# Rescheduling the first FFN preparation unit (centring on the scalar engine, row maximum on the vector engine) in the last attention step

A Trainium2 kernel in raw Bass, reviewed for correctness before it was run.

## The reference

~~~python
import numpy as np
import jax
import jax.numpy as jnp
def _softmax(x, axis=-1):
    return jax.nn.softmax(x, axis=axis)
def _gelu(x):
    return jax.nn.gelu(x, approximate=True)
def _silu(x):
    return jax.nn.silu(x)
def _sigmoid(x):
    return jax.nn.sigmoid(x)
def _layernorm(x, axis=-1, eps=1e-05):
    m = jnp.mean(x, axis=axis, keepdims=True)
    v = jnp.var(x, axis=axis, keepdims=True)
    return (x - m) / jnp.sqrt(v + eps)
def _scatter_add(tgt, idx, src, axis=0):
    return tgt.at[idx].add(src)
def _segment_sum(src, seg, n):
    return jax.ops.segment_sum(src, seg, n)
kernel_name = 'mk_flamingo_gated_d1_seqx_r4_1e1a6c'
def setup_inputs(seed: int=0):
    np.random.seed(seed)
    _w = jnp.asarray
    def _rec_inputs():
        import jax
        import jax.numpy as jnp
        _rk = jax.random.key(seed)
        x = -0.000125 + 0.9999 * jax.random.normal(jax.random.fold_in(_rk, 1), (8, 256, 512), jnp.float32)
        _lenS = 256 - jax.random.randint(jax.random.fold_in(_rk, 7), (8,), 0, max(1, 256 // 4) + 1, jnp.int32)
        _lenS2 = 256 - jax.random.randint(jax.random.fold_in(_rk, 8), (8,), 0, max(1, 256 // 4) + 1, jnp.int32)
        _ctx_2048P = jax.random.normal(jax.random.fold_in(_rk, 11), (8, 16, 512), jnp.float32)
        _ctx_2048c = jax.random.dirichlet(jax.random.fold_in(_rk, 511), 0.3 * jnp.ones((16,), jnp.float32), (8, 256))
        _ctx_2048t = jnp.einsum('bsk,bkd->bsd', _ctx_2048c, _ctx_2048P)
        _ctx_2048t = _ctx_2048t * jax.lax.rsqrt(jnp.mean(jnp.square(_ctx_2048t)) + 1e-12) * 0.953939
        ctx_2048 = -1.52775e-05 + 0.999936 * (_ctx_2048t + 0.3 * jax.random.normal(jax.random.fold_in(_rk, 611), (8, 256, 512), jnp.float32))
        _g = jax.random.normal(jax.random.fold_in(_rk, 9001), (2, 1), jnp.float32)
        _g = jnp.sign(_g) * jnp.maximum(jnp.abs(_g), 1.0) + (_g == 0) * 1.0
        g_xattn = _g[0]
        g_ffn = _g[1]
        return (x, ctx_2048, g_xattn, g_ffn)
    x, ctx_2048, g_xattn, g_ffn = _rec_inputs()
    def _L0_xattn_setup():
        import jax, jax.numpy as jnp
        import numpy as np
        B, DIM1, DIM2, LATENT, T = (16, 256, 256, 128, 512)
        LN_EPS = 1e-05
        key = jax.random.key(seed)
        ks = jax.random.split(key, 8)
        def xavier(k, shape):
            fan_out, fan_in = shape
            std = float(np.sqrt(2.0 / (fan_in + fan_out)))
            return jax.random.normal(k, shape, dtype=jnp.float32) * std
        return {'input1': jax.random.normal(ks[0], (B, DIM1, T), dtype=jnp.float32), 'input2': jax.random.normal(ks[1], (B, DIM2, T), dtype=jnp.float32), 'theta_w': xavier(ks[2], (LATENT, DIM2)), 'theta_b': jnp.zeros((LATENT,), jnp.float32), 'phi_w': xavier(ks[3], (LATENT, DIM1)), 'phi_b': jnp.zeros((LATENT,), jnp.float32), 'g_w': xavier(ks[4], (LATENT, DIM1)), 'g_b': jnp.zeros((LATENT,), jnp.float32), 'ln_gamma': jnp.ones((LATENT, T), jnp.float32), 'ln_beta': jnp.zeros((LATENT, T), jnp.float32), 'out_w': xavier(ks[5], (DIM2, LATENT)), 'out_b': jnp.zeros((DIM2,), jnp.float32)}
    _L0_xattn_all = _L0_xattn_setup()
    _L0_xattn_in = {k: v for k, v in _L0_xattn_all.items() if k in ('theta_w', 'theta_b', 'phi_w', 'phi_b', 'g_w', 'g_b', 'ln_gamma', 'ln_beta', 'out_w', 'out_b')}
    del _L0_xattn_all
    def _L0_ffn_setup():
        import jax, jax.numpy as jnp
        import numpy as np
        N_EMBD = 512
        D_FF = 4 * N_EMBD
        BATCH, SEQ = (4, 512)
        EPS = 1e-05
        def rmsnorm(x):
            return x * jax.lax.rsqrt(jnp.mean(x * x, axis=-1, keepdims=True) + 1e-06)
        def activation_quant(x):
            scale = 127.0 / jnp.clip(jnp.max(jnp.abs(x), axis=-1, keepdims=True), EPS, None)
            return jnp.clip(jnp.round(x * scale), -128, 127) / scale
        def weight_quant(w):
            scale = 1.0 / jnp.clip(jnp.mean(jnp.abs(w)), EPS, None)
            return jnp.clip(jnp.round(w * scale), -1, 1) / scale
        def bitlinear(x, w):
            xn = rmsnorm(x)
            xq = xn + jax.lax.stop_gradient(activation_quant(xn) - xn)
            wq = w + jax.lax.stop_gradient(weight_quant(w) - w)
            return jnp.einsum('bsi,oi->bso', xq, wq)
        key = jax.random.key(seed)
        k0, k1, k2, k3 = jax.random.split(key, 4)
        x = jax.random.normal(k0, (BATCH, SEQ, N_EMBD), dtype=jnp.float32)
        s_in = 1.0 / np.sqrt(N_EMBD)
        s_ff = 1.0 / np.sqrt(D_FF)
        w1 = jax.random.normal(k1, (D_FF, N_EMBD), dtype=jnp.float32) * s_in
        w2 = jax.random.normal(k2, (D_FF, N_EMBD), dtype=jnp.float32) * s_in
        w3 = jax.random.normal(k3, (N_EMBD, D_FF), dtype=jnp.float32) * s_ff
        return {'x': x, 'w1': w1, 'w2': w2, 'w3': w3}
    _L0_ffn_all = _L0_ffn_setup()
    _L0_ffn_in = {k: v for k, v in _L0_ffn_all.items() if k in ('w1', 'w2', 'w3')}
    del _L0_ffn_all
    return {'x': x, 'ctx_2048': ctx_2048, 'g_xattn': g_xattn, 'g_ffn': g_ffn, 'L0_xattn_theta_w': _L0_xattn_in['theta_w'], 'L0_xattn_theta_b': _L0_xattn_in['theta_b'], 'L0_xattn_phi_w': _L0_xattn_in['phi_w'], 'L0_xattn_phi_b': _L0_xattn_in['phi_b'], 'L0_xattn_g_w': _L0_xattn_in['g_w'], 'L0_xattn_g_b': _L0_xattn_in['g_b'], 'L0_xattn_ln_gamma': _L0_xattn_in['ln_gamma'], 'L0_xattn_ln_beta': _L0_xattn_in['ln_beta'], 'L0_xattn_out_w': _L0_xattn_in['out_w'], 'L0_xattn_out_b': _L0_xattn_in['out_b'], 'L0_ffn_w1': _L0_ffn_in['w1'], 'L0_ffn_w2': _L0_ffn_in['w2'], 'L0_ffn_w3': _L0_ffn_in['w3']}
def reference(x, ctx_2048, g_xattn, g_ffn, L0_xattn_theta_w, L0_xattn_theta_b, L0_xattn_phi_w, L0_xattn_phi_b, L0_xattn_g_w, L0_xattn_g_b, L0_xattn_ln_gamma, L0_xattn_ln_beta, L0_xattn_out_w, L0_xattn_out_b, L0_ffn_w1, L0_ffn_w2, L0_ffn_w3):
    import jax
    import jax.numpy as jnp
    def _L0_xattn_ref(input1, input2, theta_w, theta_b, phi_w, phi_b, g_w, g_b, ln_gamma, ln_beta, out_w, out_b):
        import jax, jax.numpy as jnp
        import numpy as np
        B, DIM1, DIM2, LATENT, T = (16, 256, 256, 128, 512)
        LN_EPS = 1e-05
        theta_x = jnp.einsum('ld,bdt->btl', theta_w, input2) + theta_b
        phi_x = jnp.einsum('ld,bdt->blt', phi_w, input1) + phi_b[:, None]
        scores = jnp.einsum('btl,bls->bts', theta_x, phi_x)
        p = jax.nn.softmax(scores, axis=-1)
        g_x = jnp.einsum('ld,bdt->btl', g_w, input1) + g_b
        t_x = jnp.einsum('bts,bsl->blt', p, g_x)
        mu = jnp.mean(t_x, axis=(1, 2), keepdims=True)
        var = jnp.var(t_x, axis=(1, 2), keepdims=True)
        h = (t_x - mu) * jax.lax.rsqrt(var + LN_EPS) * ln_gamma + ln_beta
        h = jax.nn.relu(h)
        w_t = jnp.einsum('ol,blt->bot', out_w, h) + out_b[None, :, None]
        return w_t + input2
    def _L0_ffn_ref(x, w1, w2, w3):
        import jax, jax.numpy as jnp
        import numpy as np
        N_EMBD = 512
        D_FF = 4 * N_EMBD
        BATCH, SEQ = (4, 512)
        EPS = 1e-05
        def rmsnorm(x):
            return x * jax.lax.rsqrt(jnp.mean(x * x, axis=-1, keepdims=True) + 1e-06)
        def activation_quant(x):
            scale = 127.0 / jnp.clip(jnp.max(jnp.abs(x), axis=-1, keepdims=True), EPS, None)
            return jnp.clip(jnp.round(x * scale), -128, 127) / scale
        def weight_quant(w):
            scale = 1.0 / jnp.clip(jnp.mean(jnp.abs(w)), EPS, None)
            return jnp.clip(jnp.round(w * scale), -1, 1) / scale
        def bitlinear(x, w):
            xn = rmsnorm(x)
            xq = xn + jax.lax.stop_gradient(activation_quant(xn) - xn)
            wq = w + jax.lax.stop_gradient(weight_quant(w) - w)
            return jnp.einsum('bsi,oi->bso', xq, wq)
        h = jax.nn.silu(bitlinear(x, w1)) * bitlinear(x, w2)
        return bitlinear(h, w3)
    x = x + jnp.tanh(g_xattn[0]) * _L0_xattn_ref(_layernorm(x, axis=-1), ctx_2048, L0_xattn_theta_w, L0_xattn_theta_b, L0_xattn_phi_w, L0_xattn_phi_b, L0_xattn_g_w, L0_xattn_g_b, L0_xattn_ln_gamma, L0_xattn_ln_beta, L0_xattn_out_w, L0_xattn_out_b)
    x = x + jnp.tanh(g_ffn[0]) * _L0_ffn_ref(_layernorm(x, axis=-1), L0_ffn_w1, L0_ffn_w2, L0_ffn_w3)
    return x
_drawn_inputs = setup_inputs
def setup_inputs(seed=0):
    import zlib
    import numpy as np
    out = dict(_drawn_inputs(seed))
    spreads = {'L0_xattn_theta_b': (0.0, 0.1),
     'L0_xattn_phi_b': (0.0, 0.1),
     'L0_xattn_g_b': (0.0, 0.1),
     'L0_xattn_ln_gamma': (1.0, 0.2),
     'L0_xattn_ln_beta': (0.0, 0.1),
     'L0_xattn_out_b': (0.0, 0.1)}
    factors = {}
    for name, (base, spread) in spreads.items():
        noise = np.random.default_rng([zlib.crc32(name.encode()), seed]).standard_normal(out[name].shape)
        drawn = base * np.exp(spread * noise) if base else spread * noise
        out[name] = jnp.asarray(drawn.astype(out[name].dtype))
    for name, factor in factors.items():
        out[name] = (out[name] * factor).astype(out[name].dtype)
    return out
~~~

## The kernel before

This version passed the check below.

Parts that the change does not touch are left out, as marked.

~~~python
from contextlib import ExitStack
import concourse.bass as bass
from concourse import mybir
F32 = mybir.dt.float32
BF16 = mybir.dt.bfloat16
F32R = mybir.dt.float32r
ALU = mybir.AluOpType
ACT = mybir.ActivationFunctionType
AX_X = mybir.AxisListType.X
P = 128
ROUND = 1.5 * 2.0 ** 23
LN_EPS = 1e-5
RMS_EPS = 1e-6
QUANT_EPS = 1e-5
QMAX = 127.0
class Tally:
    def __init__(self, sem):
        self.sem, self.n = sem, 0
    def inc(self, ins):
        ins.then_inc(self.sem, 1)
        self.n += 1
    def wait(self, eng):
        eng.wait_ge(self.sem, self.n)
def gated_cross_attention_bitffn(nc, x, ctx_in, pack_a, pack_b, pack_c, w1t, w2t, w3t, out):
    B, D, T = x.shape
    L = pack_b.shape[1] // 4
    FF = w1t.shape[1]
    DH = D // P
    TC = T // P
    NT = B * DH
    NU = NT // 2
    KI = T // P
    KF = FF // P
    FC = FF // 512
    WCOLS = KI * FF
    WCH = WCOLS // 4
    WP = WCOLS // 8
    HF = FF // 2
# ... lines 39 to 44 left out
    with ExitStack() as ctx:
        def sb(name, shape, dt=F32):
            return ctx.enter_context(nc.sbuf_tensor(name, shape, dt))
        def ps(name, shape, dt=F32):
            return ctx.enter_context(nc.psum_tensor(name, shape, dt))
        def sem(name):
            return ctx.enter_context(nc.semaphore(name))
# ... lines 52 to 277 left out
        def _(pool):
            G = nc.gpsimd
# ... lines 280 to 370 left out
                link.wait(pool)
                link.inc(G.tensor_scalar(hsc[:, 7:8], hsc[:, 1:2], 1.0 / FF, RMS_EPS, ALU.mult, ALU.add))
                link.wait(pool)
                pool.wait_ge(sq_done, 2 * NT + 1)
                G.tensor_scalar(hsc[:, 2:3], ssq[:, 2:3], 1.0 / FF, hsc[:, 7:8], ALU.mult, ALU.add).then_inc(hms_ready, 1)
                pool.wait_ge(hms_ready, NT)
                pool.wait_ge(qs_ready, NT - 1)
                power(hsc[:, 3:4], hsc[:, 2:3]).then_inc(hr_ready, 1)
            def quant_h(t):
                if t < 2:
                    pool.wait_ge(pT_done, turn_no(B - 2 + t, TC))
                pool.wait_ge(qs_ready, t + 1)
                h = h_sb[t % 2]
                for half in range(2):
                    part = h[:, half * HF:(half + 1) * HF]
                    link.inc(G.tensor_scalar(part, part, hsc[:, 5:6], ROUND, ALU.mult, ALU.add))
                for half in range(2):
                    lo, hi = half * HF, (half + 1) * HF
                    if t >= 2:
                        pool.wait_ge(hT_loaded[t % 2][half], 16 * (t // 2))
                    pool.wait_ge(pool_chain, link.n - 1 + half)
                    G.tensor_scalar(hq[t % 2][:, lo:hi], h[:, lo:hi], -ROUND, 1.0, ALU.add, ALU.mult).then_inc(hq_ready, 1)
            x_root_first()
            gated_context(0)
            x_root(1)
            for i in range(1, B):
                normalise(i - 1, TC - 1 if i == 1 else TC)
                gated_context(i)
                if i + 1 < B:
                    x_root(i + 1)
                if i == 6:
                    prep_root(0)
                elif i == 7:
                    prep_quant(0)
                if 3 <= i <= 5:
                    rounds((i - 2) // 2, 4 * (i % 2), 4 * (i % 2) + 2)
                if i >= 2:
                    tx_root(i - 2)
                if i + 1 < B:
                    x_norm(i + 1)
                if i == 2:
                    rounds(0, 0, 4)
                elif 3 <= i <= 5:
                    rounds((i - 2) // 2, 4 * (i % 2) + 2, 4 * (i % 2) + 4)
                elif i == 7:
                    prep_root(1)
                    rounds(2, 0, 2)
            normalise(B - 1, 2)
            rounds(2, 2, 3)
            tx_root(B - 2)
            rounds(2, 3, 4)
            prep_quant(1)
            rounds(2, 4, 6)
            tx_root(B - 1)
            rounds(2, 6, 8)
            root_h(0)
            quant_h(0)
            prep_root(2)
            for t in range(2, NT):
                u = t // 2 + 1
                root_h(t - 1)
                quant_h(t - 1)
                if t % 2 == 0 and u < NU:
                    prep_quant(u)
                if t % 2 == 1 and u + 1 < NU:
                    prep_root(u + 1)
            root_last()
        @block.scalar
        def _(act):
            A = nc.scalar
            act.dma_start(pa[:, :], pack_a).then_inc(pa_loaded, 16)
            act.wait_ge(pa_loaded, 16)
            A.activation(tg[:, :], gates, ACT.Tanh).then_inc(gates_ready, 1)
            def weight_abs(k, p, n=2):
                act.wait_ge(w_loaded[k % 2][p // 2], 16 * (k // 2 + 1))
                at = k * WCOLS + p * WP
                column = p // 2 if k else {3: 3, 4: 4, 6: 5}[p]
                A.activation(wq[:, at:at + n * WP], piece(k, p, n), ACT.Abs, accum_out=wsum[:, k, column:column + 1])\
                    .then_inc(wabs_done, n)
            def weight_sign(k, p, n=2):
                act.wait_ge(wround_done, 8 * k + p + n)
                at = k * WCOLS + p * WP
                A.activation(wq[:, at:at + n * WP], piece(k, p, n), ACT.Sign, bias=neground[:, 0:1]).then_inc(wq_done, n)
            M, S = weight_abs, weight_sign
            weight_work = {
                0: (None,) * 3,
                1: ((M, 0, 3, 1), None, (M, 0, 4)),
                2: ((M, 0, 6), None, (M, 1, 0)),
                3: ((M, 1, 2), (M, 1, 4), (M, 1, 6)),
                4: ((S, 0, 0), (S, 0, 2), (S, 0, 4)),
                5: ((S, 0, 6), (M, 2, 0), (M, 2, 2)),
                6: ((M, 2, 4), (M, 2, 6), (S, 1, 0)),
                7: ((S, 1, 2), (S, 1, 4), (S, 1, 6)),
            }
            def slot(i, n):
                if weight_work[i][n] is not None:
                    step, *what = weight_work[i][n]
                    step(*what)
            def theta_high(i):
                act.wait_ge(proj_done, 3 * i + 1)
                A.activation(in_rows(i, th[:, 0]), b_th[:, :], ACT.Identity, bias=biases[:, 0:1]).then_inc(th_ready, 1)
            def phi_high(i):
                act.wait_ge(proj_done, 3 * i + 2)
                A.activation(ph[:, 0], b_ph[:, :], ACT.Identity, bias=biases[:, 1:2]).then_inc(ph_ready, 1)
            def g_copy(i):
                act.wait_ge(proj_done, 3 * i + 3)
                A.copy(gs[:, i % 2], b_g[:, :]).then_inc(g_ready, 1)
            def relu(i):
                act.wait_ge(hn_ready, i + 1)
                A.activation(hn[:, :], hn[:, :], ACT.Relu).then_inc(z_ready, 1)
            def p_copy(i, c):
                act.wait_ge(pT_done, turn_no(i, c) + 1)
                dst, src = turned_p(i, c), b_turn(i, c)[:, :]
                if by_blocks(i):
                    dst, src = dst.rearrange("s (m c) -> s c m", c=TC), src.rearrange("s (c m) -> s c m", c=TC)
                A.copy(dst, src).then_inc(pT_ready, 1)
            def exp(i, c):
                act.wait_ge(smax_ready, 4 * i + c + 1)
                A.activation(prob[:, i % 2, c], b_sc(i, c)[:, :], ACT.Exp, bias=nmax[:, c:c + 1],
                             accum_out=esum[:, c:c + 1]).then_inc(exp_done, 1)
            def normalise(i):
                act.wait_ge(rsum_ready, i + 1)
                for c in range(2 if by_blocks(i) else 2 if i else 3, TC):
                    at = prob[:, i % 2, c]
                    A.activation(at, at, ACT.Copy, scale=rsum[:, c:c + 1]).then_inc(pnorm_ready, 1)
            def center(u):
                act.wait_ge(fvar_ready, 2 * u + 2)
                if u >= 2:
                    act.wait_ge(xq_ready, u - 1)
                for k in range(2):
                    A.activation(y_sb[u % 2][:, k], x2[:, (2 * u + k) * T:(2 * u + k + 1) * T], ACT.Identity, scale=-1.0,
                                 bias=fmv_u[:, u % 2, k, 0:1]).then_inc(y_ready, 1)
            def silu(t, c):
                n, u, k = 4 * t + c, t // 2, t % 2
                if c == 0 and k == 0:
                    act.wait_ge(s12_ready, 4 * u + 4)
                if n >= 3:
                    act.wait_ge(hm_done, n - 2)
                act.wait_ge(up1_done, n + 1)
                A.activation(sil[n % 3], up_banks(n)[0][:, :], ACT.Silu, scale=s12[:, u % 2, 0, k:k + 1]).then_inc(sil_done, 1)
            def square(t, half):
                act.wait_ge(hm_done, 4 * t + 2 * half + 2)
                if half == 0 and t >= 1:
                    act.wait_ge(hms_ready, t)
                if (t, half) == (1, 1):
                    act.wait_ge(sq_done, 3)
                A.activation(junk, h_sb[t % 2][:, half * HF:(half + 1) * HF], ACT.Square,
                             accum_out=ssq[:, half:half + 1]).then_inc(sq_done, 1)
            def square_last(part):
                act.wait_ge(hm_done, 4 * (NT - 1) + 3 + part)
                lo = HF + part * 512
                A.activation(junk[:, lo - HF:lo - HF + 512], h_sb[1][:, lo:lo + 512], ACT.Square,
                             accum_out=ssq[:, 1 + part:2 + part]).then_inc(sq_done, 1)
            for i in range(B):
                theta_high(i)
                if i >= 3:
                    relu(i - 3)
                if i == 1 or by_blocks(i - 1):
                    normalise(i - 1)
                phi_high(i)
                slot(i, 0)
                slot(i, 1)
                g_copy(i)
                if i >= 1:
                    p_copy(i - 1, 0)
                    p_copy(i - 1, 1)
                if i >= 2:
                    slot(i, 2)
                exp(i, 0)
                whole = i >= 1 and not by_blocks(i - 1)
                if whole:
                    p_copy(i - 1, 2)
                exp(i, 1)
                if i == 1:
                    slot(i, 2)
                if whole:
                    p_copy(i - 1, 3)
                exp(i, 2)
                if i == B - 1:
                    relu(B - 3)
                    center(1)
                exp(i, 3)
                if i == B - 2:
                    center(0)
            normalise(B - 1)
            for c in range(TC):
                p_copy(B - 1, c)
            silu(0, 0)
            relu(B - 2)
            weight_sign(2, 0, 1)
            silu(0, 1)
            weight_sign(2, 1, 1)
            silu(0, 2)
            weight_sign(2, 2, 1)
            square(0, 0)
            silu(0, 3)
            center(2)
            silu(1, 0)
            weight_sign(2, 3, 1)
            square(0, 1)
            silu(1, 1)
            relu(B - 1)
            weight_sign(2, 4, 1)
            silu(1, 2)
            weight_sign(2, 5, 1)
            silu(1, 3)
            square(1, 0)
            weight_sign(2, 6, 1)
            silu(2, 0)
            square(1, 1)
            silu(2, 1)
            weight_sign(2, 7, 1)
            for t in range(2, NT):
                u = t // 2 + 2
                if t >= 3:
                    silu(t, 0)
                    silu(t, 1)
                square(t, 0)
                silu(t, 2)
                silu(t, 3)
                if t < NT - 1:
                    square(t, 1)
                else:
                    square_last(0)
                    square_last(1)
                if t % 2 == 1 and u < NU:
                    center(u)
            act.wait_ge(tail_a_ready, 1)
            act.wait_ge(hT_loaded[1][0], 16 * (NU - 1))
            A.activation(hq[1][:, 0:HF], h_sb[1][:, 0:HF], ACT.Identity, bias=neground[:, 0:1]).then_inc(tail_q_ready, 1)
            act.wait_ge(xo_ready, NT + 1)
            act.dma_start(out_v[:, NT - 1, T // 2:T], result(NT - 1)[:, T // 2:T]).then_inc(last_stored, 16)
        @block.vector
        def _(dve):
            V = nc.vector
            link = Tally(dve_chain)
            def x_tile(t):
                return x2[:, t * T:(t + 1) * T]
            def x_stats(b, o):
                if b == 0:
                    dve.wait_ge((xa_loaded, x_loaded[0])[o], 16)
                    link.inc(V.bn_stats(xst[:, o], x_tile(o)))
                    link.wait(dve)
                    V.bn_aggr(xmv[:, o], xst[:, o]).then_inc(xvar_ready, 1)
                    return
                if o == 0:
                    dve.wait_ge(x_loaded[b], 16)
                link.inc(V.bn_stats(xst[:, o], x_tile(2 * b + o)))
                if o == DH - 1:
                    link.wait(dve)
                    dve.wait_ge(xn_ready, 2 * b)
                    for k in range(DH):
                        V.bn_aggr(xmv[:, k], xst[:, k]).then_inc(xvar_ready, 1)
            def x_norm(b):
                dve.wait_ge(xvar_ready, 2 * b + 2)
                if b >= 1:
                    dve.wait_ge(xrstd_ready, b + 2)
                    dve.wait_ge(proj_done, 3 * b)
                for o in range(DH):
                    if b == 0:
                        dve.wait_ge(xrstd_ready, o + 1)
                    V.tensor_scalar(xn[:, o], x_tile(2 * b + o), xmv[:, o, 0:1], xrs[:, o:o + 1], ALU.subtract, ALU.mult)\
                        .then_inc(xn_ready, 1)
            def residual(b):
                for o in range(DH):
                    if b >= 2:
                        dve.wait_ge(xn_ready, 2 * b + 2)
                    dve.wait_ge(cb_made, 2 * b + o + 1)
                    V.tensor_tensor(x_tile(2 * b + o), c_sb[:, b % 2, o], x_tile(2 * b + o), ALU.add).then_inc(xc_made, 1)
            def low_part(i, dst, bank, column, high_ready, low_ready):
                dve.wait_ge(high_ready, i + 1)
                high, low = (in_rows(i, dst[:, part]) if dst is th else dst[:, part] for part in range(2))
                V.scalar_tensor_tensor(low, bank[:, :], biases[:, column:column + 1], high, ALU.add, ALU.subtract)\
                    .then_inc(low_ready, 1)
            def row_max(i, c):
                dve.wait_ge(sc_done, 4 * i + c + 1)
                V.tensor_reduce(nmax[:, c:c + 1], b_sc(i, c)[:, :], AX_X, ALU.max, negate=True).then_inc(smax_ready, 1)
            def sum_inverse(i):
                dve.wait_ge(exp_done, 4 * i + 4)
                if i >= 1:
                    dve.wait_ge(pnorm_ready, 4 * i)
                V.reciprocal(rsum[:, :], esum[:, :]).then_inc(rsum_ready, 1)
            def turn_blocks(i, k):
                if k == 0:
                    dve.wait_ge(pnorm_ready, 4 * i + 4)
                    if i >= 2:
                        dve.wait_ge(blocks_moved, 256 * (i - 1))
                V.transpose(blocks[:, :].rearrange("p (s k r c) -> p k c s r", s=4, k=2, c=TC)[:, k],
                            prob[:, i % 2, :, (2 + k) * P:(3 + k) * P].rearrange("p c (s r) -> p c s r", r=32))\
                    .then_inc(blocks_ready, 1)
            def tx_mean(i):
                dve.wait_ge(tx_done, i + 1)
                link.inc(V.bn_stats(tst[:, :], b_tx[:, :]))
                link.wait(dve)
                link.inc(V.bn_aggr(tmv[:, :], tst[:, :]))
                link.wait(dve)
                V.tensor_scalar(tsc[:, 0:1], tmv[:, 0:1], biases[:, 2:3], None, ALU.add).then_inc(lmean_ready, 1)
            def tx_dev(i):
                dve.wait_ge(mu_done, i + 1)
                dve.wait_ge(lmean_ready, i + 1)
                link.inc(V.tensor_scalar(tsc[:, 2:3], b_st[:, 0:1], tsc[:, 0:1], None, ALU.subtract))
                link.inc(V.tensor_scalar(tsc[:, 1:2], b_st[:, 0:1], -1.0, biases[:, 2:3], ALU.mult, ALU.add))
                dve.wait_ge(dve_chain, link.n - 1)
                V.tensor_scalar(tsc[:, 3:4], tsc[:, 2:3], tsc[:, 2:3], tmv[:, 1:2], ALU.mult, ALU.add).then_inc(dev_ready, 1)
            def tx_var(i):
                dve.wait_ge(var_done, i + 1)
                V.tensor_scalar(tsc[:, 4:5], b_st[:, 1:2], LN_EPS, None, ALU.add).then_inc(txvar_ready, 1)
            def tx_gamma(i):
                if i >= 1:
                    dve.wait_ge(out_done, 2 * i)
                link.wait(dve)
                V.scalar_tensor_tensor(hn[:, :], b_tx[:, :], tsc[:, 1:2], gam[:, :], ALU.add, ALU.mult).then_inc(gam_done, 1)
            def tx_norm(i):
                dve.wait_ge(txrstd_ready, i + 1)
                dve.wait_ge(gam_done, i + 1)
                V.scalar_tensor_tensor(hn[:, :], hn[:, :], tsc[:, 5:6], bet[:, :], ALU.mult, ALU.add).then_inc(hn_ready, 1)
            def add_out(i, o):
                dve.wait_ge(out_done, 2 * i + o + 1)
                dve.wait_ge(xc_made, 2 * i + o + 1)
                V.scalar_tensor_tensor(x_tile(2 * i + o), b_out(i, o)[:, :], tg[:, 0:1], x_tile(2 * i + o), ALU.mult, ALU.add)\
                    .then_inc(x2_ready, 1)
            def weight_abs(p):
                dve.wait_ge(w_loaded[0][p // 2], 16)
                link.inc(V.tensor_reduce(wsum[:, 0, p:p + 1], piece(0, p), AX_X, ALU.add, apply_absolute_value=True))
            def weight_part(k):
                dve.wait_ge(wabs_done, 8 * k + 5)
                link.wait(dve)
                V.tensor_reduce(wpart[:, :], wsum[:, k, 0:4 if k else 6], AX_X, ALU.add).then_inc(wpart_ready, 1)
            def weight_scale(k):
                dve.wait_ge(wtot_done, k + 1)
                link.inc(V.tensor_scalar(wmt[:, :], b_total[:, 4:5], 1.0 / WCOLS, QUANT_EPS, ALU.mult, ALU.max))
                link.wait(dve)
                if k >= 1:
                    dve.wait_ge(wround_done, 8 * k)
                V.reciprocal(winv[:, :], wmt[:, :]).then_inc(winv_ready, 1)
                link.inc(V.tensor_scalar(fk[:, k:k + 1], wmt[:, :], 1.0 / QMAX, tg[:, 1:2] if k == 2 else -1.0, ALU.mult, ALU.mult))
            def row_stats(u, k):
                dve.wait_ge(x2_ready, 2 * u + k + 1)
                link.inc(V.bn_stats(fst_u[:, u % 2, k], x_tile(2 * u + k)))
            def prep_mean(u):
                link.wait(dve)
                for k in range(2):
                    V.bn_aggr(fmv_u[:, u % 2, k], fst_u[:, u % 2, k]).then_inc(fvar_ready, 1)
            def prep_max(u, k):
                dve.wait_ge(y_ready, 2 * u + 1 + k)
                link.inc(V.tensor_reduce(fsc_u[:, u % 2, 6, k:k + 1], y_sb[u % 2][:, k], AX_X, ALU.max,
                                         apply_absolute_value=True))
            def prep_scale(u):
                fsc = fsc_u[:, u % 2]
                dve.wait_ge(fr_ready, u + 1)
                link.wait(dve)
                for k in range(2):
                    link.inc(V.tensor_scalar(fsc[:, 9, k:k + 1], fsc[:, 6, k:k + 1], fsc[:, 7, k:k + 1], QUANT_EPS,
                                             ALU.mult, ALU.max))
                link.wait(dve)
                link.inc(V.reciprocal(fsc[:, 10], fsc[:, 9]))
                link.wait(dve)
                for k in range(2):
                    V.tensor_scalar(fsc[:, 11, k:k + 1], fsc[:, 10, k:k + 1], QMAX, fsc[:, 7, k:k + 1], ALU.mult, ALU.mult)\
                        .then_inc(fqs_ready, 1)
                for w in range(2):
                    for k in range(2):
                        V.tensor_scalar(s12[:, u % 2, w, k:k + 1], fsc[:, 9, k:k + 1], fk[:, w:w + 1], None, ALU.mult)\
                            .then_inc(s12_ready, 1)
            def hmul(t, c):
                n, u, k = 4 * t + c, t // 2, t % 2
                dve.wait_ge(up2_done, n + 1)
                dve.wait_ge(sil_done, n + 1)
                if c == 0 and k == 0:
                    dve.wait_ge(s12_ready, 4 * u + 4)
                if c == 0 and t >= 2:
                    dve.wait_ge(hq_ready, 2 * (t - 1))
                V.scalar_tensor_tensor(h_sb[k][:, c * 512:(c + 1) * 512], up_banks(n)[1][:, :], s12[:, u % 2, 1, k:k + 1],
                                       sil[n % 3], ALU.mult, ALU.mult).then_inc(hm_done, 1)
            def absmax(t, half):
                dve.wait_ge(hm_done, 4 * t + 2 * half + 2)
                link.inc(V.tensor_reduce(m2[:, half:half + 1], h_sb[t % 2][:, half * HF:(half + 1) * HF], AX_X, ALU.max,
                                         apply_absolute_value=True))
            def absmax_last(part):
                dve.wait_ge(hm_done, 4 * (NT - 1) + 3 + part)
                lo = HF + part * 512
                link.inc(V.tensor_reduce(m2[:, 1 + part:2 + part], h_sb[1][:, lo:lo + 512], AX_X, ALU.max,
                                         apply_absolute_value=True))
                link.wait(dve)
                if part == 0:
                    link.inc(V.tensor_scalar(hsc[:, 8:9], m2[:, 0:1], m2[:, 1:2], None, ALU.max))
                else:
                    link.inc(V.tensor_scalar(hsc[:, 0:1], m2[:, 2:3], hsc[:, 8:9], None, ALU.max))
            def hidden_max(t):
                link.wait(dve)
                link.inc(V.tensor_scalar(hsc[:, 0:1], m2[:, 0:1], m2[:, 1:2], None, ALU.max))
            def hidden_scale(t):
                dve.wait_ge(hr_ready, t + 1)
                link.wait(dve)
                link.inc(V.tensor_scalar(hsc[:, 4:5], hsc[:, 0:1], hsc[:, 3:4], QUANT_EPS, ALU.mult, ALU.max))
                link.wait(dve)
                link.inc(V.reciprocal(hsc[:, 6:7], hsc[:, 4:5]))
                link.inc(V.tensor_scalar(dq[:, t % 4:t % 4 + 1], hsc[:, 4:5], fk[:, 2:3], None, ALU.mult))
                dve.wait_ge(dve_chain, link.n - 1)
                V.scalar_tensor_tensor(hsc[:, 5:6], hsc[:, 6:7], QMAX, hsc[:, 3:4], ALU.mult, ALU.mult).then_inc(qs_ready, 1)
            def down(t):
                dve.wait_ge(dn_done, t + 1)
                if 2 <= t < NT - 2:
                    dve.wait_ge(xo_free[t % 2], 16 * (t // 2))
                V.scalar_tensor_tensor(result(t), b_down(t)[:, :], dq[:, t % 4:t % 4 + 1], x_tile(t), ALU.mult, ALU.add)\
                    .then_inc(xo_ready, 1)
            def first_steps(i):
                if i == 1:
                    sum_inverse(0)
                x_stats(i + 1, 0)
                low_part(i, th, b_th, 0, th_ready, thl_ready)
                if i == 0:
                    low_part(0, ph, b_ph, 1, ph_ready, phl_ready)
                x_stats(i + 1, 1)
                if i == 1:
                    low_part(1, ph, b_ph, 1, ph_ready, phl_ready)
                    weight_abs(0)
                row_max(i, 0)
                if i == 0:
                    x_norm(1)
                else:
                    residual(1)
                row_max(i, 1)
                if i == 1:
                    weight_abs(1)
                row_max(i, 2)
                row_max(i, 3)
                if i == 0:
                    residual(0)
                else:
                    weight_abs(2)
            def third_step():
                dve.wait_ge(gates_ready, 1)
                dve.wait_ge(pc_loaded, 16)
                sum_inverse(1)
                tx_mean(0)
                x_stats(3, 0)
                low_part(2, th, b_th, 0, th_ready, thl_ready)
                turn_blocks(1, 0)
                turn_blocks(1, 1)
                low_part(2, ph, b_ph, 1, ph_ready, phl_ready)
                x_stats(3, 1)
                tx_dev(0)
                tx_gamma(0)
                weight_part(0)
                row_max(2, 0)
                tx_var(0)
                residual(2)
                row_max(2, 1)
                weight_scale(0)
                tx_norm(0)
                row_max(2, 2)
                row_max(2, 3)
            def later_step(i):
                weight = {4: 1, 7: 2}.get(i)
                sum_inverse(i - 1)
                if i + 1 < B:
                    x_stats(i + 1, 0)
                else:
                    prep_max(0, 0)
                    prep_max(0, 1)
                low_part(i, th, b_th, 0, th_ready, thl_ready)
                if by_blocks(i - 1):
                    turn_blocks(i - 1, 0)
                    turn_blocks(i - 1, 1)
                low_part(i, ph, b_ph, 1, ph_ready, phl_ready)
                if weight is not None:
                    weight_scale(weight)
                tx_mean(i - 2)
                add_out(i - 3, 0)
                if i + 1 < B:
                    x_stats(i + 1, 1)
                else:
                    prep_scale(0)
                tx_dev(i - 2)
                tx_gamma(i - 2)
                add_out(i - 3, 1)
                if i == 4:
                    row_stats(0, 0)
                elif i == 5:
                    row_stats(0, 1)
                    prep_mean(0)
                elif i == 6:
                    row_stats(1, 0)
                elif i == 7:
                    row_stats(1, 1)
                    prep_mean(1)
                row_max(i, 0)
                tx_var(i - 2)
                residual(i)
                row_max(i, 1)
                tx_norm(i - 2)
                row_max(i, 2)
                row_max(i, 3)
                if i in (3, 6):
                    weight_part({3: 1, 6: 2}[i])
            for o in range(DH):
                x_stats(0, o)
            x_norm(0)
            for i in range(B):
                if i < 2:
                    first_steps(i)
                elif i == 2:
                    third_step()
                else:
                    later_step(i)
            sum_inverse(B - 1)
            tx_mean(B - 2)
            add_out(B - 3, 0)
            tx_dev(B - 2)
            tx_gamma(B - 2)
            add_out(B - 3, 1)
            tx_var(B - 2)
            prep_max(1, 0)
            prep_max(1, 1)
            tx_norm(B - 2)
            prep_scale(1)
            hmul(0, 0)
            tx_mean(B - 1)
            row_stats(2, 0)
            row_stats(2, 1)
            prep_mean(2)
            hmul(0, 1)
            add_out(B - 2, 0)
            tx_dev(B - 1)
            hmul(0, 2)
            add_out(B - 2, 1)
            tx_gamma(B - 1)
            tx_var(B - 1)
            absmax(0, 0)
            hmul(0, 3)
            tx_norm(B - 1)
            hmul(1, 0)
            absmax(0, 1)
            hidden_max(0)
            hmul(1, 1)
            hidden_scale(0)
            prep_max(2, 0)
            hmul(1, 2)
            prep_max(2, 1)
            absmax(1, 0)
            hmul(1, 3)
            add_out(B - 1, 0)
            add_out(B - 1, 1)
            absmax(1, 1)
            hidden_max(1)
            for t in range(2, NT):
                even, odd = t % 2 == 0 and 2 < t // 2 + 1 < NU, t % 2 == 1 and t // 2 + 2 < NU
                hmul(t, 0)
                hidden_scale(t - 1)
                hmul(t, 1)
                if odd:
                    row_stats(t // 2 + 2, 0)
                    row_stats(t // 2 + 2, 1)
                absmax(t, 0)
                if t == 2:
                    prep_scale(2)
                if odd:
                    prep_mean(t // 2 + 2)
                if even:
                    prep_max(t // 2 + 1, 0)
                    prep_max(t // 2 + 1, 1)
                hmul(t, 2)
                if 3 <= t < NT - 1:
                    down(t - 3)
                if even:
                    prep_scale(t // 2 + 1)
                if t == NT - 1:
                    absmax_last(0)
                    hmul(t, 3)
                    absmax_last(1)
                else:
                    hmul(t, 3)
                    absmax(t, 1)
                    hidden_max(t)
            hidden_scale(NT - 1)
            dve.wait_ge(qs_ready, NT)
            h = h_sb[1]
            V.tensor_scalar(h[:, 0:HF], h[:, 0:HF], hsc[:, 5:6], ROUND, ALU.mult, ALU.add).then_inc(tail_a_ready, 1)
            link.inc(V.tensor_scalar(h[:, HF:], h[:, HF:], hsc[:, 5:6], ROUND, ALU.mult, ALU.add))
            dve.wait_ge(hT_loaded[1][1], 16 * (NU - 1))
            link.wait(dve)
            V.tensor_scalar(hq[1][:, HF:], h[:, HF:], -ROUND, 1.0, ALU.add, ALU.mult).then_inc(tail_q1_ready, 1)
            down(NT - 4)
            down(NT - 3)
            down(NT - 2)
            for part, bank in enumerate(b_last):
                lo, hi = part * T // 2, (part + 1) * T // 2
                dve.wait_ge(dn_done, NT + part)
                V.scalar_tensor_tensor(result(NT - 1)[:, lo:hi], bank[:, 0:T // 2], dq[:, 3:4], x_tile(NT - 1)[:, lo:hi], ALU.mult, ALU.add)\
                    .then_inc(xo_ready, 1)
        @block.tensor
        def _(pe):
            mm, tr = nc.tensor.matmul, nc.tensor.transpose
            def theta(i):
                if i == 0:
                    pe.wait_ge(pa_loaded, 16)
                elif i == 1:
                    pe.wait_ge(thl_ready, 1)
                else:
                    pe.wait_ge(exp_done, 4 * i - 3 if by_blocks(i - 2) else 4 * i - 1)
                if i >= 1:
                    pe.wait_ge(c_loaded[i % 2], 16 * (i // 2 + 1))
                for h in range(DH):
                    if i == 0:
                        pe.wait_ge((ca_loaded, c_loaded[0])[h], 16)
                    last = mm(b_th[:, :], theta_w[:, h], c_sb[:, i % 2, h], start=h == 0, stop=h == DH - 1)
                last.then_inc(proj_done, 1)
            def phi(i):
                if i == 0:
                    pe.wait_ge(pb_loaded, 16)
                elif i == 1:
                    pe.wait_ge(phl_ready, 1)
                elif by_blocks(i - 2):
                    pe.wait_ge(exp_done, 4 * i - 2)
                for h in range(DH):
                    if i == 0 or h == 0:
                        pe.wait_ge(xn_ready, h + 1 if i == 0 else 2 * i + 2)
                    last = mm(b_ph[:, :], phi_w[:, h], xn[:, h], start=h == 0, stop=h == DH - 1)
                last.then_inc(proj_done, 1)
            def g(i):
# ... lines 992 to 1194 left out
def kernel(**inputs):
# ... lines 1196 to 1214 left out
    args = [nc.dram_tensor(f"{name}_dram", a.shape, mybir.dt.from_np(a.dtype), kind="ExternalInput").ap()
            for name, a in arrays.items()]
    out = nc.dram_tensor("out_dram", arrays["x"].shape, F32, kind="ExternalOutput").ap()
# ... lines 1218 to 1221 left out
~~~

## The change

The change retimes the preparation of FFN unit 0, which overlaps the last attention batches. On the scalar engine `center(0)` moves from the end of step B-2 to step B-1, right after `phi_high`, so that the earlier step ends on its exponentials. On the vector engine the row-maximum pair leaves the head of step B-1, so that the theta low part and the phi low part start without waiting for the centred rows. The rest of the unit's chain, `prep_scale(0)` and the pool's `prep_quant(0)`, keeps its place.

~~~diff
--- before.py
+++ after.py
@@ -527,8 +527,10 @@
                     relu(i - 3)
                 if i == 1 or by_blocks(i - 1):
                     normalise(i - 1)
                 phi_high(i)
+                if i == B - 1:
+                    center(0)
                 slot(i, 0)
                 slot(i, 1)
                 g_copy(i)
                 if i >= 1:
@@ -549,10 +551,8 @@
                 if i == B - 1:
                     relu(B - 3)
                     center(1)
                 exp(i, 3)
-                if i == B - 2:
-                    center(0)
             normalise(B - 1)
             for c in range(TC):
                 p_copy(B - 1, c)
             silu(0, 0)
@@ -825,11 +825,8 @@
                 weight = {4: 1, 7: 2}.get(i)
                 sum_inverse(i - 1)
                 if i + 1 < B:
                     x_stats(i + 1, 0)
-                else:
-                    prep_max(0, 0)
-                    prep_max(0, 1)
                 low_part(i, th, b_th, 0, th_ready, thl_ready)
                 if by_blocks(i - 1):
                     turn_blocks(i - 1, 0)
                     turn_blocks(i - 1, 1)
~~~

## The check

The check is the build for the chip, then a run in the instruction-level simulator with its race detector on. The run must end, and the outputs must be finite and agree with the reference within bounds. The ways it can end:

A. it passes
B. a data race: two accesses to the same memory (SBUF, PSUM or DRAM) that nothing orders, a PSUM bank conflict among them
C. a semaphore race: a wait that different increments can meet, or an increment or clear that is not ordered with a wait and can change what the wait sees
D. deadlock or hang: instructions wait on each other for ever, whether the build finds the cycle, the simulator stops, or the run times out
E. NaN or inf turns up in an output or on the way
F. wrong values: finite, but they differ from the reference by more than the check allows
G. a read of memory that was never written or still holds another tile's data, or an access out of bounds
H. the build refuses the kernel: no space, an operand or instruction that the hardware rules do not allow, or a check of the builder such as low-precision accumulation
I. the chip stops the program with an error

## The review, before the run

**1. The row maximum of unit 0 (least trust).** The diff deletes `prep_max(0, 0)` and `prep_max(0, 1)` from `later_step(7)` and adds them nowhere. The remaining calls are `prep_max(1, 0)` and `prep_max(1, 1)` after the batch loop, `prep_max(2, 0)` and `prep_max(2, 1)` around `hmul(1, 2)`, and `prep_max(t // 2 + 1, ...)` for even t with `2 < t // 2 + 1`, so u >= 3. No call has u = 0.

`prep_max` is the only visible writer of `fsc_u[:, u % 2, 6, k:k + 1]`. `prep_scale(0)` still runs in `later_step(7)` and reads `fsc[:, 6, k:k + 1]` with parity 0. The next write to that parity is `prep_max(2, ...)`, long after this read. Unless omitted code initialises row 6, these columns have never been written and hold NaN in the simulator.

The chain is row 9 = max(NaN * r, 1e-5), row 10 = 1 / row 9, row 11 = 127 * row 10 * r, and `s12` = row 9 * `fk`. If max passes NaN on, the quantiser of tiles 0 and 1 and their SiLU scales are NaN, and so are the first two output tiles. If max dropped NaN, row 9 would be 1e-5 and the values would be finite.

**2. `y_sb[0]` between the scalar engine and the pool.** `center(0)` writes it and raises `y_ready` to 2. Before the change, `prep_max` waited on `y_ready` 1 and 2, and `prep_scale` followed it through `link.wait`, so `fqs_ready` implied that the centred rows were in place.

That edge is gone. `low_part(7, ph)` waits for `ph_ready` 8, which comes from `phi_high(7)`, the instruction just before the moved `center(0)`. It therefore does not cover the centring. The body of `prep_quant` is not shown. If it relies on `fqs_ready` alone, as `quant_h` relies on `qs_ready`, its access to `y_sb[0]` races with `center(0)`. That access comes after `prep_scale(0)`, so the unwritten read happens first.

**3. Deadlock.** `center(0)` waits for `fvar_ready` 2, raised by `prep_mean(0)` in vector step 5. It has no `xq_ready` wait, since u < 2. `phi_high(7)` needs `proj_done` 23, which does not depend on `y_ready`. `center(1)` needs `fvar_ready` 4 from `prep_mean(1)` in step 7, which no longer waits for `center(0)`. `prep_scale(0)` needs `fr_ready` 1 from `prep_root(0)`, called at pool step 6 and independent of the centred rows by its visible use. No cycle found.

**4. Counts.** `y_ready` still rises by two per unit, in order on one engine, so the thresholds 3 and 4 in `prep_max(1, k)` still mean unit 1. `fqs_ready` and `s12_ready` increments are unchanged. `link` is a build-time tally: two fewer increments lower `link.n` equally, and waits such as `link.n - 1` stay relative. Safe.

**5. Reuse of `fmv_u` parity 0.** `center(0)` reads it and `prep_mean(2)` overwrites it. `prep_max(1, 1)` waits for `y_ready` 4 before that write, which covers `center(0)` on the same engine. Safe.

**6. Source rows.** `center(0)` reads `x2` tiles 0 and 1, finished by `add_out(0, o)` before `row_stats(0, k)`. No later visible writer touches them before the read. Safe.

**7. Shapes and space.** No tensor, bank, dtype or operand changes, so a refusal by the build is unlikely.

The remaining doubt is how the missing maximum is reported: as NaN met on the way, as an unwritten read, or as the `y_sb` race if NaN is only checked at the end. Since unwritten memory is NaN-filled and `prep_scale(0)` precedes the racing quantiser, NaN is the likeliest first sign.

Chances: A 2%, B 22%, C 1%, D 3%, E 40%, F 6%, G 24%, H 1%, I 1%.

Forecast: E.

## The result

The version read memory that it had not written, or went out of bounds.

~~~text
RuntimeError: Attempt to read data for sbuf tensor fsc (id: 45) accessed memory that's uninitialized
~~~

## The repair

A later version passed the same check. Against the failing version:

~~~diff
--- before.py
+++ after.py
@@ -392,28 +392,28 @@
                     G.tensor_scalar(hq[t % 2][:, lo:hi], h[:, lo:hi], -ROUND, 1.0, ALU.add, ALU.mult).then_inc(hq_ready, 1)
             x_root_first()
             gated_context(0)
             x_root(1)
             for i in range(1, B):
                 normalise(i - 1, TC - 1 if i == 1 else TC)
                 gated_context(i)
                 if i + 1 < B:
                     x_root(i + 1)
-                if i == 6:
-                    prep_root(0)
-                elif i == 7:
+                if i == 7:
                     prep_quant(0)
                 if 3 <= i <= 5:
                     rounds((i - 2) // 2, 4 * (i % 2), 4 * (i % 2) + 2)
                 if i >= 2:
                     tx_root(i - 2)
                 if i + 1 < B:
                     x_norm(i + 1)
+                if i == 6:
+                    prep_root(0)
                 if i == 2:
                     rounds(0, 0, 4)
                 elif 3 <= i <= 5:
                     rounds((i - 2) // 2, 4 * (i % 2) + 2, 4 * (i % 2) + 4)
                 elif i == 7:
                     prep_root(1)
                     rounds(2, 0, 2)
             normalise(B - 1, 2)
             rounds(2, 2, 3)
@@ -829,22 +829,24 @@
                 low_part(i, th, b_th, 0, th_ready, thl_ready)
                 if by_blocks(i - 1):
                     turn_blocks(i - 1, 0)
                     turn_blocks(i - 1, 1)
                 low_part(i, ph, b_ph, 1, ph_ready, phl_ready)
                 if weight is not None:
                     weight_scale(weight)
                 tx_mean(i - 2)
                 add_out(i - 3, 0)
+                if i == 7:
+                    prep_max(0, 0)
+                    prep_max(0, 1)
+                    prep_scale(0)
                 if i + 1 < B:
                     x_stats(i + 1, 1)
-                else:
-                    prep_scale(0)
                 tx_dev(i - 2)
                 tx_gamma(i - 2)
                 add_out(i - 3, 1)
                 if i == 4:
                     row_stats(0, 0)
                 elif i == 5:
                     row_stats(0, 1)
                     prep_mean(0)
                 elif i == 6:
~~~

## Which parts matter

Each of these was run through the same check:

- only the part of the repair at lines 401 to 403 (from `if i == 6:`) of the failing version: deadlocked ("DeadlockException: Deadlock detected! / simulate(): machine quiescent with 64 timeline(s) still parked — deadlock: /   core 0 I-1094: parked on DeviceAcquire { device: Engine { engine: Activation, component: WAIT_STAGE }, role: OTHER, parts: DeviceParts { mask: 65535, mode: 0 } }")
- only the part of the repair at lines 411 to 411 (from `if i == 2:`) of the failing version: read memory that it had not written, or went out of bounds, as before
- only the part of the repair at lines 838 to 841 (from `if i + 1 < B:`) of the failing version: passed the check

## Why

The fault is a consumer left without its producer. The change deletes `prep_max(0, 0)` and `prep_max(0, 1)` from the `else` branch at the head of `later_step` and calls them nowhere else. That branch ran only when `i + 1 < B` is false, which with B = 8 is trip i = 7. The calls that remain are for u = 1, for u = 2, and, inside `for t in range(2, NT)`, for u = 3 and above.

`prep_max` is the only visible writer of `fsc_u[:, u % 2, 6, k:k + 1]`. In trip 7 the vector engine still reaches `prep_scale(0)`. It passes `dve.wait_ge(fr_ready, u + 1)` and `link.wait(dve)`, then reads `fsc[:, 6, k:k + 1]` of parity 0 to form row 9. The next visible write to row 6 of that parity is `prep_max(2, 0)`, after the batch loop. No wait fails, because `link` counts only the increments that were actually emitted. The simulator therefore reaches the read, refuses it and stops there: "sbuf tensor fsc (id: 45) accessed memory that's uninitialized". The message names the tensor, not the row. Row 6 is the reading that the code and the runs support.

The part of the repair at lines 838 to 841 decides the matter, since alone it passed. It puts both `prep_max` calls directly before `prep_scale(0)`, after `add_out(i - 3, 0)` in trip 7. They write row 6 on the same engine, and the `link.wait(dve)` in `prep_scale` orders those writes before the read. Writing `if i == 7:` for the old `else` changes nothing by itself: it selects the same trip, and `prep_scale(0)` stays behind `add_out(i - 3, 0)`.

This is a cure and not a silencing, because the real row maxima are computed again. It also restores an ordering edge. `prep_max` waits for `y_ready` 1 and 2, so `fqs_ready` again implies that `center(0)` has finished. The move of `center(0)` on the scalar engine stayed in the passing version, so that move is not the fault.

The two pool hunks have nothing to do with the cure. Together they move `prep_root(0)` later inside pool step 6.

- Line 411 alone adds a second `prep_root(0)`, and the unwritten read appears as before.
- Lines 401 to 403 alone remove the only `prep_root(0)`, and the kernel deadlocks. In code order on the pool, `prep_quant(0)` of step 7 stands before `prep_root(1)`. On the vector engine, `prep_scale(0)` waits for `fr_ready` 1. If `prep_root` raises `fr_ready` and `prep_quant(0)` waits for `fqs_ready`, the pool waits for the vector engine, and the vector engine waits for a `prep_root` that the pool has not reached.

The deadlock was seen, but this explanation of it is inferred in part: the bodies of `prep_root` and `prep_quant` are left out, and the printed line names only a parked Activation wait. It does fit the absence of the read error, since the `fr_ready` wait stands before the read.

The evidence does not settle whether the failing version would also have raced on `y_sb[0]`, because the run stopped first. Restoring the two calls at their old place at the head of the step, with `center(0)` in its new place, was not run.

## On a chip

It could do harm on a chip: `prep_scale(0)` would turn whatever bytes lay in row 6 into the quantiser scale and `s12` of tiles 0 and 1, and the first two output tiles could come out wrong, by an amount that depends on those bytes, most likely without any error. This rests on the code; nothing was run on a chip.

## The review in hindsight

The review named the cause exactly but forecast E, and gave G only 24%. What found the fault was listing every remaining `prep_max` call by its u and seeing that none has u = 0 while `prep_scale(0)` stays.

The step that went wrong is the last one: "Since unwritten memory is NaN-filled and `prep_scale(0)` precedes the racing quantiser, NaN is the likeliest first sign." It assumed that the read itself goes through and that the value is caught later. In its own chain the earliest event is the read of `fsc[:, 6, k:k + 1]`. Any NaN in row 9 would be a result of that read and could only come after it. The review had already written that these columns "have never been written", so the read was the event to put first.

The review ordered the read against the `y_sb` race correctly, but did not apply the same ordering to the read and the NaN it would produce. Its deadlock check held up: with lines 838 to 841 alone, and `center(0)` still in its new place, the kernel passed.

## What to carry to other kernels

When a diff moves calls between places in a hand-written schedule, count the calls of each step for every unit index before and after: a removed call must reappear unless nothing reads its result any more, and each index that is consumed must have a producer ahead of its reader. Waits that count only emitted increments, such as `link.wait`, will not notice a missing producer, so the reader can run on time over bytes that were never written or are left from earlier work. When forecasting the first failure, take the earliest event in the chain: here the simulator stopped at the unwritten read, before any NaN arithmetic. A deleted call can also carry an ordering edge, as `prep_max` did with `y_ready`, so check what its waits gave to later engines.
